# A change to a kernel

A Trainium2 kernel in Tile for eight cores. Each change is traced through the code before it is run; then its result is given, and at the end why.

## The inputs

From the reference program:

~~~python
kernel_name = 'mk_adaln_d1_jaxref_r8_41a9a2'
_drawn_inputs = setup_float32
def setup_float32(seed: int=0):
    np.random.seed(seed)
    _w = jnp.asarray
    def _L0_attn_setup():
        import jax, jax.numpy as jnp
        import numpy as np
        NUM_HEADS = 16
        key = jax.random.key(0)
        k1, k2, k3 = jax.random.split(key, 3)
        B, S, H = (2, 256, 256)
        x = jax.random.normal(k1, (B, S, H), dtype=jnp.float32)
        lim_qkv = (6.0 / (H + 3 * H)) ** 0.5
        lim_out = (6.0 / (H + H)) ** 0.5
        Wqkv = jax.random.uniform(k2, (3 * H, H), jnp.float32, -lim_qkv, lim_qkv)
        bqkv = jnp.zeros((3 * H,), jnp.float32)
        Wout = jax.random.uniform(k3, (H, H), jnp.float32, -lim_out, lim_out)
        bout = jnp.zeros((H,), jnp.float32)
        return {'x': x, 'Wqkv': Wqkv, 'bqkv': bqkv, 'Wout': Wout, 'bout': bout}
    _L0_attn_in = _L0_attn_setup()
    def _L0_ffn_setup():
        import jax, jax.numpy as jnp
        import numpy as np
        E, H, I = (8, 256, 512)
        TOP_K = 1
        B, S = (1, 256)
        key = jax.random.key(0)
        ks = jax.random.split(key, 7)
        std = 0.02
        return {'hidden_states': jax.random.normal(ks[0], (B, S, H), dtype=jnp.float32), 'router_w': jax.random.normal(ks[1], (E, H), dtype=jnp.float32) * std, 'gate_up_proj': jax.random.normal(ks[2], (E, H, 2 * I), dtype=jnp.float32) * std, 'down_proj': jax.random.normal(ks[3], (E, I, H), dtype=jnp.float32) * std, 'shared_gate_w': jax.random.normal(ks[4], (H, I), dtype=jnp.float32) * std, 'shared_up_w': jax.random.normal(ks[5], (H, I), dtype=jnp.float32) * std, 'shared_down_w': jax.random.normal(ks[6], (I, H), dtype=jnp.float32) * std}
    _L0_ffn_in = _L0_ffn_setup()
    _L0_c = _w((lambda *s: np.random.randn(*s).astype(np.float32) * 0.05)(4, 256))
    _L0_wmod = _w((lambda *s: np.random.randn(*s).astype(np.float32) * 0.05)(256, 6 * 256) * 256 ** (-0.5))
    _d = {'L0_attn_x': _L0_attn_in['x'], 'L0_attn_Wqkv': _L0_attn_in['Wqkv'], 'L0_attn_bqkv': _L0_attn_in['bqkv'], 'L0_attn_Wout': _L0_attn_in['Wout'], 'L0_attn_bout': _L0_attn_in['bout'], 'L0_ffn_router_w': _L0_ffn_in['router_w'], 'L0_ffn_gate_up_proj': _L0_ffn_in['gate_up_proj'], 'L0_ffn_down_proj': _L0_ffn_in['down_proj'], 'L0_ffn_shared_gate_w': _L0_ffn_in['shared_gate_w'], 'L0_ffn_shared_up_w': _L0_ffn_in['shared_up_w'], 'L0_ffn_shared_down_w': _L0_ffn_in['shared_down_w'], 'L0_c': _L0_c, 'L0_wmod': _L0_wmod}
    _x0 = _d['L0_attn_x']
    _d['L0_attn_x'] = jax.random.normal(jax.random.fold_in(jax.random.key(0), 1), (4, 512, 256), dtype=_x0.dtype)
    del _x0
    return _d
def setup_float32(seed=0):
    import zlib
    import numpy as np
    out = dict(_drawn_inputs(seed))
    spreads = {'L0_attn_bqkv': (0.0, 0.309), 'L0_attn_bout': (0.0, 0.332)}
    factors = {'L0_ffn_router_w': 8.0,
     'L0_ffn_gate_up_proj': 8.0,
     'L0_ffn_down_proj': 8.0,
     'L0_ffn_shared_gate_w': 8.0,
     'L0_ffn_shared_up_w': 8.0,
     'L0_ffn_shared_down_w': 8.0}
    for name, (base, spread) in spreads.items():
        noise = np.random.default_rng([zlib.crc32(name.encode()), seed]).standard_normal(out[name].shape)
        drawn = base * np.exp(spread * noise) if base else spread * noise
        out[name] = jnp.asarray(drawn.astype(out[name].dtype))
    for name, factor in factors.items():
        out[name] = (out[name] * factor).astype(out[name].dtype)
    return out
def setup_inputs():
    return {k: jnp.asarray(v).astype(jnp.bfloat16) for k, v in setup_float32(0).items()}
~~~

## The kernel

This version passes the check below. Parts that the changes do not touch are left out, as marked.

~~~python
from concourse import bass, mybir
import concourse.tile as tile
from concourse.libnrt import PhysicalAddress, get_dma_mask_from_physical, logical_to_physical_core_id
F32 = mybir.dt.float32
I32 = mybir.dt.int32
BF = mybir.dt.bfloat16
H16 = mybir.dt.float16
ACT = mybir.ActivationFunctionType
ALU = mybir.AluOpType
AX = mybir.AxisListType
ET = mybir.EngineType
SAFE_HI = 1.1420073898156842e26
SAFE_LO = 8.756510762696521e-27
def input_shard_spec():
    b = ("core_a", "core_b")
    return {
        "L0_attn_x": (b, None, None),
        "L0_c": (b, None),
    }
def kernel(tc, ins, outs):
    nc = tc.nc
    x_d = ins["L0_attn_x"]
# ... lines 23 to 35 left out
    V, A, P, G, S = nc.vector, nc.scalar, nc.tensor, nc.gpsimd, nc.sync
    import contextlib
    with contextlib.ExitStack() as st:
        cp = st.enter_context(tc.tile_pool(name="const", bufs=1))
        wp = st.enter_context(tc.tile_pool(name="work", bufs=2))
        ps = st.enter_context(tc.psum_pool(name="ps", bufs=1))
        def big(shape, dt, name):
            return ps.tile(shape, dt, tag="big", bufs=2, name=name)
        def ob(shape, dt, name):
            return ps.tile(shape, dt, tag="ob", bufs=2, name=name)
        def sm(shape, dt, name):
            return ps.tile(shape, dt, tag="sm", bufs=2, name=name)
        def T(shape, dt, name):
            return cp.tile(shape, dt, name=name)
# ... lines 50 to 55 left out
        A.dma_start(out=xt[:, 0:2], in_=xr[:, 0:2])
# ... lines 57 to 59 left out
        wq = T([128, 6, 256], BF, "wq")
# ... lines 61 to 69 left out
        xo = T([128, 2, 256], BF, "xo")
# ... lines 71 to 74 left out
        rw = T([8, 256], BF, "rw")
# ... lines 76 to 117 left out
        G.affine_select(out=idf[:], in_=idf[:], pattern=[[-1, 128]], compare_op=ALU.not_equal, fill=1.0, base=0, channel_multiplier=1)
        G.affine_select(out=mask2[:], in_=mask2[:], pattern=[[1, 2], [2, 64]], compare_op=ALU.is_ge, fill=0.0, base=0, channel_multiplier=-1)
        G.affine_select(out=Mc[:], in_=Mc[:], pattern=[[-16, 8]], compare_op=ALU.is_ge, fill=0.0, base=0, channel_multiplier=1)
        G.affine_select(out=Mc[:], in_=Mc[:], pattern=[[16, 8]], compare_op=ALU.is_ge, fill=0.0, base=15, channel_multiplier=-1)
        PN = [T([128, 16, 128], BF, "PN0"), T([128, 16, 128], BF, "PN1")]
# ... lines 123 to 126 left out
        def pool_consts():
            G.memset(Va[:, :, :, 16:17], 1.0)
            G.memset(PN[0][:, :, 0:64], 0.0)
            G.iota(iota_s[:], pattern=[[256, 8], [1, 64]], base=0, channel_multiplier=0, allow_small_or_imprecise_dtypes=True)
            for hf in range(2):
                G.iota(iota_p[hf * 64:(hf + 1) * 64, :], pattern=[[512, 4]], base=256 * hf, channel_multiplier=1, allow_small_or_imprecise_dtypes=True)
            G.iota(e256[:], pattern=[[2, 8]], base=0, channel_multiplier=0, allow_small_or_imprecise_dtypes=True)
            G.affine_select(out=tri[:], in_=tri[:], pattern=[[1, 128]], compare_op=ALU.is_gt, fill=0.0, base=0, channel_multiplier=-1)
            G.memset(PN[1][:, :, 0:64], 0.0)
        idb = T([128, 128], BF, "idb")
# ... lines 137 to 139 left out
        def keep_warm(p, n):
            for _ in range(n):
                P.matmul(p[:, 0:512], lhsT=warm[:, 0:128], rhs=warm[:], start=True, stop=True)
# ... lines 143 to 145 left out
        for k in range(2):
            P.matmul(pc[:, k:k + 1], lhsT=crow[:, 128 * k:128 * k + 128], rhs=one1[:], start=True, stop=True)
        keep_warm(pwarm, 3)
        par_p = P.partition_id() % 2
        ce = T([128, 2], F32, "ce")
        A.activation(ce[:], pc[:], ACT.Exp, scale=-1.0)
        cr = T([128, 2], F32, "cr")
        scf = T([128, 2], F32, "scf")
# ... lines 154 to 157 left out
        z1 = T([128, 4, 256], H16, "z1")
        hT = T([128, 2, 512], H16, "hT")
        def bn(t):
            V.bn_stats(st1[:, t, :], xt[:, t, :])
        def ag(t):
            V.bn_aggr(mv1[:, t, :], st1[:, t, :])
        def rstd1(hf):
            r = rs1[:, 2 * hf:2 * hf + 2]
            A.activation(r, mv1[:, 2 * hf:2 * hf + 2, 1], ACT.Ln, bias=eps[:])
        def rstd1b(hf):
            r = rs1[:, 2 * hf:2 * hf + 2]
            A.activation(r, r, ACT.Exp, scale=-0.5)
        def ln_z(hf):
            for t in (2 * hf, 2 * hf + 1):
                V.tensor_scalar(z1[:, t, :], xt[:, t, :], mv1[:, t, 0:1], rs1[:, t:t + 1], ALU.subtract, ALU.mult)
        def ln_T(hf):
            pp = []
            for k in range(2):
                p = ob([128, 256], H16, "hTp")
                for i in range(2):
                    P.transpose(p[:, i * 128:(i + 1) * 128], z1[:, 2 * hf + i, k * 128:(k + 1) * 128], idh[:])
                pp.append(p)
            return pp
        def ln_evac(hf, pp):
            sl = slice(256 * hf, 256 * hf + 256)
            V.tensor_scalar(hT[:, 0, sl], pp[0][:], mA[:, 2:3], mA[:, 0:1], ALU.mult, ALU.add)
            if hf:
                V.tensor_scalar(hT[:, 1, sl], pp[1][:], mA[:, 3:4], mA[:, 1:2], ALU.mult, ALU.add)
            else:
                A.activation(hT[:, 1, sl], pp[1][:], ACT.Identity, scale=mA[:, 3:4], bias=mA[:, 1:2])
        def modcols(base, name):
            p = sm([128, 4], F32, name + "_p")
            for i in range(4):
                for k in range(2):
                    P.matmul(p[:, i:i + 1], lhsT=wm[:, k, base + 128 * i: base + 128 * (i + 1)], rhs=schl[:, 0, k:k + 1], start=(k == 0), stop=(k == 1 and i < 2))
                if i >= 2:
                    P.matmul(p[:, i:i + 1], lhsT=ones_b[:], rhs=orow[:, 0:1], start=False, stop=True)
            m = T([128, 4], F32, name)
            A.copy(m[:], p[:])
            return m
        def wtrans(src, j0, name):
            p = sm([128, 2, 256], BF, name)
            for k in range(2):
                for j in range(2):
                    P.transpose(p[:, k, j * 128:(j + 1) * 128], src[:, j0 + j, k * 128:(k + 1) * 128], idb[:])
            return p
        bq16 = T([128, 256], H16, "bq16")
        wqkT = T([128, 2, 2, 256], H16, "wqkT")
        wvT = T([128, 2, 256], H16, "wvT")
        bn(0)
        bn(1)
        V.tensor_scalar(ce[:], ce[:], 1.0, None, ALU.add)
        ag(0)
        ag(1)
        V.reciprocal(cr[:], ce[:])
        rstd1(0)
        rstd1b(0)
        A.copy(Mh[:], Mc[:].unsqueeze(2).to_broadcast([128, 8, 128]))
        V.tensor_tensor(scf[:], pc[:], cr[:], ALU.mult)
        V.tensor_copy(schl[:, 0, :], scf[:])
        ln_z(0)
        V.tensor_tensor(schl[:, 1, :], scf[:], schl[:, 0, :], ALU.subtract)
        mA = modcols(0, "mA")
        ppa = ln_T(0)
        pq = wtrans(wq, 0, "pq")
        pk = wtrans(wq, 2, "pk")
        bn(2)
        ln_evac(0, ppa)
        V.tensor_scalar(wqkT[:, 0], pq[:], 0.25, None, ALU.mult)
        A.copy(wqkT[:, 1], pk[:])
        pxr = ob([128, 528], BF, "pxr")
        for k in range(2):
            for t in range(2):
                P.transpose(pxr[:, 256 * k + 128 * t:256 * k + 128 * t + 128], xo[:, t, k * 128:(k + 1) * 128], idb[:])
        for k in range(2):
            P.transpose(pxr[:, 512 + 8 * k:520 + 8 * k], rw[:, k * 128:(k + 1) * 128], idb[0:8, 0:8])
        xrT = T([128, 528], BF, "xrT")
        G.tensor_scalar(bq16[:], brow[:, 0:256], 0.25, None, ALU.mult)
        bn(3)
        ag(2)
        ag(3)
        pool_consts()
        mask = T([128, 64], BF, "mask")
# ... lines 241 to 243 left out
        KT = [T([128, 2, 256], H16, "KT0"), T([128, 2, 256], H16, "KT1")]
        def q_mm(hf):
            p = sm([128, 2, 128], F32, "qp")
            for g in range(2):
                for k in range(2):
                    own = hT[:, k, 256 * hf:256 * hf + 256].rearrange("p (i two) -> p two i", two=2)[:, bass.ds(par_p, 1)].rearrange("p a i -> p (a i)")
                    P.matmul(p[:, g, :], lhsT=wqkT[:, 0, k, 128 * g:128 * g + 128], rhs=own, start=(k == 0), stop=False)
                P.matmul(p[:, g, :], lhsT=bq16[:, 128 * g:128 * g + 128], rhs=ones_b[:], start=False, stop=True)
            return p
        def k_mm(hf):
            p = sm([128, 2, 256], F32, "kp")
            for g in range(2):
                for k in range(2):
                    P.matmul(p[:, g, :], lhsT=wqkT[:, 1, k, 128 * g:128 * g + 128], rhs=hT[:, k, 256 * hf:256 * hf + 256], start=(k == 0), stop=(k == 1))
            return p
        def v_mm(hf):
            p = sm([128, 2, 256], F32, "vp")
            for i in range(2):
                kb = 2 * hf + i
                for k in range(2):
                    P.matmul(p[:, i, :], lhsT=hT[:, k, kb * 128:(kb + 1) * 128], rhs=wvT[:, k, :], start=(k == 0), stop=(k == 1))
            return p
        def v_evac(hf, p):
            V.tensor_tensor(Va[:, 2 * hf:2 * hf + 2, :, 0:16], p[:].rearrange("p i (h d) -> p i h d", d=16),
                            bv[:].rearrange("p (h d) -> p h d", d=16).unsqueeze(1).to_broadcast([128, 2, 16, 16]), ALU.add)
        def q_expand(hf, g):
            V.tensor_tensor(Qm[hf][:, g], Mh[:], Qc[hf][:, g].unsqueeze(1).to_broadcast([128, 8, 128]), ALU.mult)
        PTs = {}
        def sc_mm(t, kb, g):
            p = big([128, 2, 512], F32, "s")
            kt = KT[kb // 2]
            for i in range(2):
                gg = i if g is None else g
                r = Qm[t][:, gg, :, 64:128] if g is None else Qm[t][:, gg, 4 * i:4 * i + 4, :]
                P.matmul(p[:, i, :], lhsT=kt[:, gg, (kb % 2) * 128:(kb % 2) * 128 + 128], rhs=r, start=True, stop=True)
            return p
        def exp_(t, kb, g, p):
            if g is None:
                A.activation(PN[t][:, :, 64:128], p[:].rearrange("p g (h m) -> p (g h) m", m=64), ACT.Exp)
                return
            pt = PTs[t, kb, g] = T([128, 8, 128], BF, f"PT{t}{kb}{g}")
            A.activation(pt[:], p[:].rearrange("p i (h m) -> p (i h) m", m=128), ACT.Exp)
        def mask_(t, kb, g):
            if g is None:
                v = PN[t][:, :, 64:128]
                V.tensor_tensor(v, v, mask[:].unsqueeze(1).to_broadcast([128, 16, 64]), ALU.mult)
            elif kb == 2 * t:
                v = PTs[t, kb, g][:, :, 0:64]
                V.tensor_tensor(v, v, mask[:].unsqueeze(1).to_broadcast([128, 8, 64]), ALU.mult)
# ... lines 293 to 295 left out
        def pv_mm(t, kb, g):
            hs = range(16) if g is None else range(8 * g, 8 * g + 8)
            us = U1 if t else U0
            for h in hs:
                l = PN[t][:, h, :] if g is None else PTs[t, kb, g][:, h % 8, :]
                P.matmul(O[t][:, 17 * h:17 * h + 17], lhsT=l, rhs=Va[:, kb, h, :], start=((t, kb, g) == us[0] and h == hs[0]), stop=((t, kb, g) == us[-1] and h == hs[-1]))
        sps = {}
        mg = T([128, 10], F32, "mg")
        mB, gv = mg[:, 0:4], mg[:, 4:10]
        gs = T([128, 4], F32, "gs")
        gcol = T([128, 4], F32, "gcol")
# ... lines 307 to 310 left out
        wos = T([128, 2, 256], H16, "wos")
        woT = T([128, 2, 256], H16, "woT")
        sdg = T([128, 4, 256], BF, "sdg")
        srow = T([128, 512], H16, "srow")
        wr = T([128, 2, 16], F32, "wr")
        w2 = T([128, 2, 8], F32, "w2")
        c8 = T([128, 8], F32, "c8")
        wosF = T([128, 2, 256], F32, "wosF")
        Mw = T([128, 2, 8], F32, "Mw")
        xoTf = T([128, 2, 256], F32, "xoTf")
        lgt = T([128, 2, 8], F32, "lgt")
        atTf = T([128, 2, 2, 128], F32, "atTf")
        def m_wr():
            for k in range(2):
                G.tensor_scalar(wr[:, k, 0:8], xrT[:, 512 + 8 * k:520 + 8 * k], mB[:, 2 + k:3 + k], None, ALU.mult)
                G.tensor_scalar(wr[:, k, 8:16], xrT[:, 512 + 8 * k:520 + 8 * k], mB[:, k:k + 1], None, ALU.mult)
        def m_xoT():
            for k in range(2):
                G.tensor_scalar(xoTf[:, k], xrT[:, 256 * k:256 * k + 256], gv[:, 4 + k:5 + k], None, ALU.add)
        def m_w2():
            p = sm([128, 16], F32, "pcl")
            for k in range(2):
                P.matmul(p[:], lhsT=ones_f[:], rhs=wr[:, k], start=(k == 0), stop=(k == 1))
            for k in range(2):
                V.scalar_tensor_tensor(w2[:, k], p[:, 0:8], -1.0 / 256.0, wr[:, k, 0:8], ALU.mult, ALU.add)
            V.tensor_copy(c8[:], p[:, 8:16])
        def m_M():
            p = sm([128, 2, 8], F32, "pM")
            for k in range(2):
                for j in range(2):
                    P.matmul(p[:, k], lhsT=wosF[:, j, 128 * k:128 * k + 128], rhs=w2[:, j], start=(j == 0), stop=(j == 1))
            V.tensor_copy(Mw[:], p[:])
        sbr, cbr = srow[:, 0:256], srow[:, 256:512]
        def m_gates():
            p = big([128, 10], F32, "pgm")
            for i in range(4):
                for k in range(2):
                    P.matmul(p[:, i:i + 1], lhsT=wm[:, k, 768 + 128 * i:896 + 128 * i], rhs=schl[:, 0, k:k + 1], start=(k == 0), stop=(k == 1 and i < 2))
                if i >= 2:
                    P.matmul(p[:, i:i + 1], lhsT=ones_b[:], rhs=orow[:, 0:1], start=False, stop=True)
            for j in range(4):
                base = (512, 640, 1280, 1408)[j]
                n = 0
                for a in range(2):
                    for k in range(2):
                        P.matmul(p[:, 4 + j:5 + j], lhsT=wm[:, k, base:base + 128], rhs=schl[:, a, k:k + 1], start=(n == 0), stop=(n == 3))
                        n += 1
            for j in range(2):
                P.matmul(p[:, 8 + j:9 + j], lhsT=bor[:, 128 * j:128 * j + 128], rhs=ones_b[:, 0:1], start=True, stop=True)
            return p
        def m_gates2(p):
            V.tensor_copy(mg[:], p[:])
        def m_gates3():
            G.tensor_scalar(gs[:], gv[:, 0:4], 0.0, 2.0, ALU.is_ge, ALU.mult)
            G.tensor_scalar(gs[:], gs[:], -1.0, None, ALU.add)
            G.tensor_tensor(gcol[:], gv[:, 0:4], gs[:], ALU.mult)
            G.tensor_scalar(gcol[:], gcol[:], 0.25, None, ALU.max)
            G.tensor_tensor(gcol[:], gcol[:], gs[:], ALU.mult)
            G.tensor_tensor(gv[:, 4:6], gv[:, 4:6], gcol[:, 0:2], ALU.mult)
            m_wr()
            for j in range(2):
                G.tensor_scalar(wos[:, j], wo[:, j], gcol[:, j:j + 1], None, ALU.mult)
            m_xoT()
            for j in range(2):
                G.tensor_scalar(dbo[:, j], idh[:], gv[:, 4 + j:5 + j], None, ALU.mult)
            for j in range(4):
                G.tensor_scalar(dmb[:, j], idh[:], mB[:, j:j + 1], None, ALU.mult)
            for j in range(2):
                G.tensor_scalar(dgb[:, j], idh[:], gcol[:, 2 + j:3 + j], None, ALU.mult)
        def m_gb():
            p = sm([128, 256], F32, "pgb")
            for j in range(2):
                P.matmul(p[:, 128 * j:128 * j + 128], lhsT=ones_h[:], rhs=dgb[:, j], start=True, stop=True)
            return p
        def m_gb2(p):
            A.copy(gb[:], p[:])
        def m_sdg():
            G.tensor_tensor(sdg[:], sdn[:], gb[:].unsqueeze(1).to_broadcast([128, 4, 256]), ALU.mult)
        def m_rows():
            p = sm([128, 512], F32, "prow")
            for j in range(4):
                P.matmul(p[:, 128 * j:128 * j + 128], lhsT=ones_h[:], rhs=dmb[:, j], start=True, stop=True)
            return p
        def m_wo():
            p = sm([128, 2, 256], H16, "pw")
            for k in range(2):
                for j in range(2):
                    P.transpose(p[:, k, j * 128:(j + 1) * 128], wos[:, j, k * 128:(k + 1) * 128], idh[:])
            V.tensor_copy(woT[:], p[:])
        x1 = T([128, 2, 256], F32, "x1")
        h2 = T([128, 2, 256], BF, "h2")
        h2T = T([128, 2, 256], BF, "h2T")
# ... lines 403 to 405 left out
        at = T([128, 2, 16, 16], H16, "at")
        atT = T([128, 2, 2, 128], H16, "atT")
        z2 = T([128, 2, 256], H16, "z2")
        h2a = T([128, 2, 256], H16, "h2a")
        mv = T([128, 2, 2], F32, "mv")
        s2 = T([128, 2, 6], F32, "s2")
        rs = T([128, 2], F32, "rs")
        pst = {}
        def p_norm(t):
            o = O[t][:, 0:272].rearrange("p (h d) -> p h d", d=17)
            V.reciprocal(rcp[:, t], o[:, :, 16])
            V.tensor_tensor(at[:, t], o[:, :, 0:16], rcp[:, t].unsqueeze(2).to_broadcast([128, 16, 16]), ALU.mult)
        def p_tr(t, pool):
            pt = pool([128, 2, 128], H16, "atTp")
            for k in range(2):
                P.transpose(pt[:, k, :], at[:, t].rearrange("p h d -> p (h d)")[:, k * 128:(k + 1) * 128], idh[:])
            V.tensor_copy(atT[:, t], pt[:])
            A.copy(atTf[:, t], pt[:])
        def p_res(t, pool):
            px = pool([128, 256], F32, "px")
            pst["px", t] = px
            P.matmul(px[:], lhsT=idb[:], rhs=xo[:, t, :], start=True, stop=False)
            for j in range(2):
                P.matmul(px[:, 128 * j:128 * j + 128], lhsT=ones_h[:], rhs=dbo[:, j], start=False, stop=False)
        def p_out(t):
            px = pst["px", t]
            for k in range(2):
                P.matmul(px[:], lhsT=atT[:, t, k, :], rhs=woT[:, k, :], start=False, stop=(k == 1))
        def p_st(t):
            V.bn_stats(s2[:, t], pst["px", t][:])
            V.bn_aggr(mv[:, t], s2[:, t])
        def p_rs(t):
            A.activation(rs[:, t:t + 1], mv[:, t, 1:2], ACT.Ln, bias=eps[:])
            A.activation(rs[:, t:t + 1], rs[:, t:t + 1], ACT.Exp, scale=-0.5)
        def p_z2(t):
            px = pst["px", t]
            V.tensor_scalar(z2[:, t], px[:], mv[:, t, 0:1], rs[:, t:t + 1], ALU.subtract, ALU.mult)
        def p_h2(t):
            p_h2a(t)
            V.tensor_tensor(h2[:, t, :], h2a[:, t], sbr, ALU.add)
        def p_h2a(t):
            V.tensor_tensor(h2a[:, t], z2[:, t], cbr, ALU.mult)
        def p_x1(t):
            A.copy(x1[:, t, :], pst["px", t][:])
        def p_hT(t, pool):
            p = pool([128, 2, 128], BF, "h2Tp")
            for k in range(2):
                P.transpose(p[:, k, :], h2[:, t, k * 128:(k + 1) * 128], idb[:])
            A.copy(h2T[:, :, t * 128:(t + 1) * 128], p[:])
        def p_lg(t):
            pl = sm([128, 8], F32, "pl")
            pst["pl", t] = pl
            for k in range(2):
                P.matmul(pl[:], lhsT=xoTf[:, k, t * 128:(t + 1) * 128], rhs=w2[:, k, :], start=(k == 0), stop=False)
            for k in range(2):
                P.matmul(pl[:], lhsT=atTf[:, t, k, :], rhs=Mw[:, k, :], start=False, stop=(k == 1))
        def p_logit(t):
            V.scalar_tensor_tensor(lgt[:, t], pst["pl", t][:], rs[:, t:t + 1], c8[:], ALU.mult, ALU.add)
        def p_max(t):
            V.tensor_reduce(lgm[:, t:t + 1], lgt[:, t], AX.X, ALU.max)
        def p_oh(t):
            V.tensor_scalar(oh[:, t, :], lgt[:, t], lgm[:, t:t + 1], None, ALU.is_ge)
        sid = T([128, 2], F32, "sid")
        srk = T([128, 2, 8], F32, "srk")
        sc = T([128, 2], F32, "sc")
        D = T([128, 2, 512], BF, "D")
        sidb = T([128, 2, 128], H16, "sidb")
        def rank(t):
            p = sm([128, 8], F32, "pcs")
            if t:
                P.matmul(p[:], lhsT=ones_b[:], rhs=oh[:, 0, :], start=True, stop=False)
            P.matmul(p[:], lhsT=ones_h[:], rhs=e256[:], start=(t == 0), stop=False)
            P.matmul(p[:], lhsT=tri[:], rhs=oh[:, t, :], start=False, stop=True)
            V.scalar_tensor_tensor(srk[:, t], p[:], 0.0, oh[:, t], ALU.add, ALU.mult, accum_out=sid[:, t:t + 1])
        def score(t):
            A.activation(sc[:, t:t + 1], lgm[:, t:t + 1], ACT.Tanh, scale=0.5)
        def score2(t):
            V.tensor_scalar(sc[:, t:t + 1], sc[:, t:t + 1], 0.5, 0.5, ALU.mult, ALU.add)
        def mkD(t):
            V.tensor_scalar(D[:, t, :], iota_s[:].rearrange("p e r -> p (e r)"), sid[:, t:t + 1], sc[:, t:t + 1], ALU.is_equal, ALU.mult)
        O = [ob([128, 512], F32, "O0"), ob([128, 512], F32, "O1")]
        qp = q_mm(0)
        kp = k_mm(0)
        rstd1(1)
        A.copy(Qc[0][:, 0], qp[:, 0])
        rstd1b(1)
        A.copy(Qc[0][:, 1], qp[:, 1])
        A.copy(KT[0][:], kp[:])
        A.copy(xrT[:], pxr[:])
        q_expand(0, 0)
        sps[0] = sc_mm(*units[0])
        exp_(*units[0], sps[0])
        ln_z(1)
        ppb = ln_T(1)
        gp = m_gates()
        q_expand(0, 1)
        ln_evac(1, ppb)
        m_gates2(gp)
        sps[1] = sc_mm(*units[1])
        qp1 = q_mm(1)
        V.tensor_copy(Qc[1][:], qp1[:])
        keep = {}
        def ex(u):
            exp_(*units[u], sps[u])
        def sc_(u):
            sps[u] = sc_mm(*units[u])
        def pv_(u):
            pv_mm(*units[u])
        def mk(u):
            mask_(*units[u])
        m_gates3()
        sc_(2)
        pv = wtrans(wq, 4, "pv")
        q_expand(1, 0)
        mk(0)
        q_expand(1, 1)
        V.tensor_copy(wvT[:], pv[:])
        kp = k_mm(1)
        ex(1)
        sc_(3)
        V.tensor_copy(KT[1][:], kp[:])
        mk(1)
        vp = v_mm(0)
        ex(2)
        sc_(4)
        v_evac(0, vp)
        ex(3)
        sc_(5)
        mk(2)
        pv_(0)
        pv_(1)
        vp = v_mm(1)
        ex(4)
        sc_(6)
        pv_(2)
        p_norm(0)
        v_evac(1, vp)
        pv_(3)
        m_wo()
        m_w2()
        ex(5)
        sc_(7)
        mk(5)
        p_tr(0, sm)
        pv_(4)
        ex(6)
        sc_(8)
        mk(6)
        pv_(5)
        p_res(0, ob)
        p_out(0)
        p_st(0)
        ex(7)
        sc_(9)
        mk(7)
        pv_(6)
        V.tensor_copy(wosF[:], wos[:])
        m_M()
        ex(8)
        pv_(7)
        pr = m_rows()
        ex(9)
        p_rs(0)
        p_lg(0)
        pv_(8)
        A.copy(srow[:], pr[:])
        pv_(9)
        pg = big([128, 4, 256], F32, "pg")
        pu = big([128, 4, 256], F32, "pu")
        def sh_gu(w, p, t, fs=range(4)):
            sl = slice(t * 128, (t + 1) * 128)
            for f in fs:
                for k in range(2):
                    P.matmul(p[:, f, sl], lhsT=sgu[:, k, w, f * 128:(f + 1) * 128], rhs=h2T[:, k, sl], start=(k == 0), stop=(k == 1))
        sact = T([128, 4, 256], BF, "sact")
        sil = T([128, 4, 256], BF, "sil")
        xs = T([128, 2, 512], BF, "xs")
        wsc = T([128, 1], F32, "wsc")
# ... lines 584 to 589 left out
        G.tensor_scalar(fa[:], rc32, SAFE_LO, None, ALU.is_ge)
        G.tensor_scalar(fc[:], rc32, SAFE_HI, None, ALU.is_le)
        G.tensor_tensor(fa[:], fa[:], fc[:], ALU.mult)
        G.tensor_scalar(fb[:, 0:32], fa[:], -1.0, 1.0, ALU.mult, ALU.add)
        p_logit(0)
        p_z2(0)
        p_res(1, ob)
        p_tr(1, sm)
        p_max(0)
        p_h2a(0)
        A.activation(wsc[:], lgm[:, 0:1], ACT.Exp, scale=-1.0)
        p_oh(0)
        p_out(1)
        V.tensor_tensor(h2[:, 0, :], h2a[:, 0], sbr, ALU.add)
        p_hT(0, sm)
        p_st(1)
        p_rs(1)
        A.preload_act_table_set("silu_and_others")
        rank(0)
        p_lg(1)
        V.tensor_scalar(wsc[:], wsc[:], 1.0, None, ALU.add)
        sh_gu(0, pg, 0)
        sh_gu(1, pu, 0)
        V.reciprocal(sc[:, 0:1], wsc[:])
        mkD(0)
        p_logit(1)
        p_z2(1)
        p_max(1)
        p_h2a(1)
        p_oh(1)
        V.tensor_tensor(h2[:, 1, :], h2a[:, 1], sbr, ALU.add)
        p_x1(0)
        score(1)
        rank(1)
        p_hT(1, sm)
        score2(1)
        mkD(1)
        p_x1(1)
        gbp = m_gb()
        pxs = [ob([128, 512], F32, "pxs0"), ob([128, 512], F32, "pxs1")]
        for t in range(2):
            for k in range(2):
                P.matmul(pxs[k][:], lhsT=h2[:, t, k * 128:(k + 1) * 128], rhs=D[:, t, :], start=(t == 0), stop=(t == 1))
            if t == 0:
                sh_gu(0, pg, 1)
        sh_gu(1, pu, 1)
        for t in range(2):
            sl_ = slice(128 * t, 128 * t + 128)
            A.activation(sil[:, :, sl_], pg[:, :, sl_], ACT.Silu)
        V.tensor_tensor(sact[:, :, 0:128], sil[:, :, 0:128], pu[:, :, 0:128], ALU.mult)
        for c in range(2):
            V.tensor_copy(xs[:, 0, 256 * c:256 * c + 256], pxs[0][:, 256 * c:256 * c + 256])
            A.copy(xs[:, 1, 256 * c:256 * c + 256], pxs[1][:, 256 * c:256 * c + 256])
        V.tensor_copy(fi[:], sid[:])
        V.tensor_tensor(sact[:, :, 128:256], sil[:, :, 128:256], pu[:, :, 128:256], ALU.mult)
        V.tensor_scalar(fi[:], fi[:], 192, None, ALU.bitwise_and)
        V.tensor_copy(sidb[:], sid[:].unsqueeze(2).to_broadcast([128, 2, 128]))
        V.tensor_copy(fb[:, 32:34], fi[:])
        m_gb2(gbp)
        srf = T([128, 256], F32, "srf")
        DT = T([128, 4, 256], BF, "DT")
        def mkDT(pr_):
            G.tensor_scalar(DT[:, pr_, :], srf[:], iota_p[:, pr_:pr_ + 1], None, ALU.is_equal)
        Y = [ob([128, 256], F32, "Y0"), ob([128, 256], F32, "Y1")]
        act = T([128, 8, 4, 64], BF, "act")
        ysb = T([128, 4, 256], BF, "ysb")
        def ex_gu(pr_):
            p = big([128, 2, 8, 64], F32, "eg")
            for i in range(2):
                e = 2 * pr_ + i
                for f in range(8):
                    for k in range(2):
                        P.matmul(p[:, i, f, :], lhsT=gu[:, e, k, f * 128:(f + 1) * 128], rhs=xs[:, k, 64 * e:64 * e + 64], start=(k == 0), stop=(k == 1))
            sl = wp.tile([128, 2, 4, 64], BF, name="sl")
            n = 2 if pr_ == 3 else 1
            for i in range(n):
                A.activation(sl[:, i:i + 3 - n], p[:, i:i + 3 - n, 0:4, :], ACT.Silu)
            for i in range(n):
                V.tensor_tensor(act[:, 2 * pr_ + i:2 * pr_ + i + 3 - n], sl[:, i:i + 3 - n], p[:, i:i + 3 - n, 4:8, :], ALU.mult)
        def ex_dn(pr_):
            py = sm([128, 256], F32, "py")
            for i in range(2):
                e = 2 * pr_ + i
                for f in range(4):
                    P.matmul(py[64 * i:64 * i + 64, :], lhsT=act[:, e, f, :], rhs=dn[:, e, f, :], start=(f == 0), stop=(f == 3), tile_position=(0, 64 * i))
            V.tensor_tensor(ysb[:, pr_, :], py[:], gb[:], ALU.mult)
        def ex_sc(pr_):
            for t in range(2):
                ex_sc1(pr_, t)
        def ex_sc1(pr_, t):
            P.matmul(Y[t][:], lhsT=DT[:, pr_, t * 128:(t + 1) * 128], rhs=ysb[:, pr_, :], start=False, stop=(pr_ == 3))
        ex_gu(0)
        psr = sm([128, 2, 128], F32, "psr")
        for t in range(2):
            P.matmul(psr[:, t, :], lhsT=sidb[:, t, :], rhs=idh[:], start=True, stop=True)
        A.copy(srf[:], psr[:].rearrange("p t i -> p (t i)"))
        pfl = sm([1, 34], F32, "pfl")
        P.matmul(pfl[:], lhsT=ones_b[:, 0:1], rhs=fb[:], start=True, stop=True)
        ffl = T([1, 1], F32, "ffl")
        flag_t = T([1, 1], I32, "flag_t")
        m_sdg()
        for pr_ in range(4):
            mkDT(pr_)
        ex_gu(1)
        for t in range(2):
            for f in range(4):
                P.matmul(Y[t][:], lhsT=sact[:, f, t * 128:(t + 1) * 128], rhs=sdg[:, f, :], start=(f == 0), stop=False)
        V.tensor_reduce(ffl[:], pfl[:], AX.X, ALU.add)
        ex_gu(2)
        V.tensor_copy(flag_t[:], ffl[:])
        ex_dn(0)
        ex_dn(1)
        flag = nc.values_load(flag_t[:], min_val=0, max_val=1 << 20, skip_runtime_bounds_check_because="a count")
        ex_gu(3)
        ex_sc(0)
        ex_sc(1)
# ... lines 706 to 710 left out
        def slow():
# ... lines 712 to 720 left out
            for t in range(2):
                for h in range(16):
                    g = h // 8
                    p = big([128, 512], F32, "ss")
                    for kb in range(2):
                        P.matmul(p[:, 256 * kb:256 * kb + 256], lhsT=Qm[t][:, g, h % 8, :], rhs=KT[kb][:, g, :], start=True, stop=True)
                    V.tensor_tensor(sm_s[:], p[:], mneg[:, t, bass.ds(par_v, 1), :].rearrange("p a k -> p (a k)"), ALU.add)
                    V.tensor_reduce(sm_m[:], sm_s[:], AX.X, ALU.max)
                    V.tensor_scalar(sm_m[:], sm_m[:], -1.0, None, ALU.mult)
                    A.activation(sm_p[:], sm_s[:], ACT.Exp, bias=sm_m[:])
                    pt = sm([128, 4, 128], BF, "st")
                    for kb in range(4):
                        P.transpose(pt[:, kb, :], sm_p[:, 128 * kb:128 * kb + 128], idb[:])
                    V.tensor_copy(sm_t[:], pt[:])
                    po = sm([128, 17], F32, "so")
                    for kb in range(4):
                        P.matmul(po[:], lhsT=sm_t[:, kb, :], rhs=Va[:, kb, h, :], start=(kb == 0), stop=(kb == 3))
                    V.reciprocal(sm_r[:], po[:, 16:17])
                    V.tensor_scalar(at[:, t, h, :], po[:, 0:16], sm_r[:], None, ALU.mult)
            for t in range(2):
                p_tr(t, sm)
                p_res(t, big)
                p_out(t)
                p_st(t)
                p_rs(t)
                p_lg(t)
                p_logit(t)
                p_max(t)
                p_oh(t)
                p_z2(t)
                p_h2(t)
                p_x1(t)
                p_hT(t, sm)
                score(t)
                score2(t)
# ... lines 756 to 761 left out
            for e in range(9):
                if e < 8:
                    px_ = sm([128, 2, 256], F32, "dpx")
                    for t in range(2):
                        V.tensor_scalar(de[:], oh[:, t, :], sc[:, t:t + 1], None, ALU.mult)
                        V.tensor_scalar(dg[:], idf[:], de[:, e:e + 1], None, ALU.mult)
                        for k in range(2):
                            P.matmul(px_[:, k, 128 * t:128 * t + 128], lhsT=h2[:, t, k * 128:(k + 1) * 128], rhs=dg[:], start=True, stop=True)
                    V.tensor_copy(dx[:], px_[:])
                x_, wd = (dx, dn[:, e]) if e < 8 else (h2T, sdn[:])
                ph = [big([128, 4, 256], F32, "dpg"), big([128, 4, 256], F32, "dpu")]
                for w in range(2):
                    for f in range(4):
                        for k in range(2):
                            wl = gu[:, e, k, 512 * w + 128 * f:512 * w + 128 * f + 128] if e < 8 else sgu[:, k, w, 128 * f:128 * f + 128]
                            P.matmul(ph[w][:, f, :], lhsT=wl, rhs=x_[:, k, :], start=(k == 0), stop=(k == 1))
                A.activation(ds_[:], ph[0][:], ACT.Silu)
# ... lines 779 to 796 left out
                def phys(lg):
                    return logical_to_physical_core_id(lg, arm.node_id_4, trn_type="TRN2")
# ... lines 799 to 812 left out
~~~

## The check

Each version is built for the chip and then run in the instruction-level simulator with its race detector on. The run must end, and the outputs must be finite and agree with the reference within bounds. A version can fail by a data race, a semaphore race, a deadlock, NaN or inf, wrong values, a read of memory that it has not written, or a refusal by the build. The simulator fills memory that was never written with NaN and refuses most reads of bytes that still belong to an earlier tile. Tile gives a tile its slot at its first write; tiles of one tag take their slots in the order in which the code first writes them, while other ready work may be reordered; a deadlock over slots is found when the kernel is built.

## Change 1, to the kernel above

~~~diff
--- before.py
+++ after.py
@@ -181,10 +181,7 @@
         def ln_evac(hf, pp):
             sl = slice(256 * hf, 256 * hf + 256)
             V.tensor_scalar(hT[:, 0, sl], pp[0][:], mA[:, 2:3], mA[:, 0:1], ALU.mult, ALU.add)
-            if hf:
-                V.tensor_scalar(hT[:, 1, sl], pp[1][:], mA[:, 3:4], mA[:, 1:2], ALU.mult, ALU.add)
-            else:
-                A.activation(hT[:, 1, sl], pp[1][:], ACT.Identity, scale=mA[:, 3:4], bias=mA[:, 1:2])
+            A.activation(hT[:, 1, sl], pp[1][:], ACT.Identity, scale=mA[:, 3:4], bias=mA[:, 1:2])
         def modcols(base, name):
             p = sm([128, 4], F32, name + "_p")
             for i in range(4):
@@ -225,13 +222,6 @@
         ln_evac(0, ppa)
         V.tensor_scalar(wqkT[:, 0], pq[:], 0.25, None, ALU.mult)
         A.copy(wqkT[:, 1], pk[:])
-        pxr = ob([128, 528], BF, "pxr")
-        for k in range(2):
-            for t in range(2):
-                P.transpose(pxr[:, 256 * k + 128 * t:256 * k + 128 * t + 128], xo[:, t, k * 128:(k + 1) * 128], idb[:])
-        for k in range(2):
-            P.transpose(pxr[:, 512 + 8 * k:520 + 8 * k], rw[:, k * 128:(k + 1) * 128], idb[0:8, 0:8])
-        xrT = T([128, 528], BF, "xrT")
         G.tensor_scalar(bq16[:], brow[:, 0:256], 0.25, None, ALU.mult)
         bn(3)
         ag(2)
@@ -320,13 +310,23 @@
         xoTf = T([128, 2, 256], F32, "xoTf")
         lgt = T([128, 2, 8], F32, "lgt")
         atTf = T([128, 2, 2, 128], F32, "atTf")
+        rwT = T([128, 2, 8], F32, "rwT")
+        def m_rw():
+            p = sm([128, 2, 8], BF, "pr")
+            for k in range(2):
+                P.transpose(p[:, k, :], rw[:, k * 128:(k + 1) * 128], idb[0:8, 0:8])
+            V.tensor_copy(rwT[:], p[:])
         def m_wr():
             for k in range(2):
-                G.tensor_scalar(wr[:, k, 0:8], xrT[:, 512 + 8 * k:520 + 8 * k], mB[:, 2 + k:3 + k], None, ALU.mult)
-                G.tensor_scalar(wr[:, k, 8:16], xrT[:, 512 + 8 * k:520 + 8 * k], mB[:, k:k + 1], None, ALU.mult)
+                G.tensor_scalar(wr[:, k, 0:8], rwT[:, k], mB[:, 2 + k:3 + k], None, ALU.mult)
+                G.tensor_scalar(wr[:, k, 8:16], rwT[:, k], mB[:, k:k + 1], None, ALU.mult)
         def m_xoT():
-            for k in range(2):
-                G.tensor_scalar(xoTf[:, k], xrT[:, 256 * k:256 * k + 256], gv[:, 4 + k:5 + k], None, ALU.add)
+            p = sm([128, 2, 256], BF, "pxr")
+            for k in range(2):
+                for t in range(2):
+                    P.transpose(p[:, k, 128 * t:128 * t + 128], xo[:, t, k * 128:(k + 1) * 128], idb[:])
+            for k in range(2):
+                V.tensor_scalar(xoTf[:, k], p[:, k], gv[:, 4 + k:5 + k], None, ALU.add)
         def m_w2():
             p = sm([128, 16], F32, "pcl")
             for k in range(2):
@@ -359,7 +359,7 @@
                 P.matmul(p[:, 8 + j:9 + j], lhsT=bor[:, 128 * j:128 * j + 128], rhs=ones_b[:, 0:1], start=True, stop=True)
             return p
         def m_gates2(p):
-            V.tensor_copy(mg[:], p[:])
+            A.copy(mg[:], p[:])
         def m_gates3():
             G.tensor_scalar(gs[:], gv[:, 0:4], 0.0, 2.0, ALU.is_ge, ALU.mult)
             G.tensor_scalar(gs[:], gs[:], -1.0, None, ALU.add)
@@ -367,10 +367,9 @@
             G.tensor_scalar(gcol[:], gcol[:], 0.25, None, ALU.max)
             G.tensor_tensor(gcol[:], gcol[:], gs[:], ALU.mult)
             G.tensor_tensor(gv[:, 4:6], gv[:, 4:6], gcol[:, 0:2], ALU.mult)
-            m_wr()
             for j in range(2):
                 G.tensor_scalar(wos[:, j], wo[:, j], gcol[:, j:j + 1], None, ALU.mult)
-            m_xoT()
+            m_wr()
             for j in range(2):
                 G.tensor_scalar(dbo[:, j], idh[:], gv[:, 4 + j:5 + j], None, ALU.mult)
             for j in range(4):
@@ -420,47 +419,52 @@
             for k in range(2):
                 P.transpose(pt[:, k, :], at[:, t].rearrange("p h d -> p (h d)")[:, k * 128:(k + 1) * 128], idh[:])
             V.tensor_copy(atT[:, t], pt[:])
-            A.copy(atTf[:, t], pt[:])
-        def p_res(t, pool):
-            px = pool([128, 256], F32, "px")
+            if t:
+                A.copy(atTf[:, t], pt[:])
+            else:
+                G.tensor_copy(atTf[:, t], atT[:, t])
+        def p_res(t, px, first=True):
             pst["px", t] = px
-            P.matmul(px[:], lhsT=idb[:], rhs=xo[:, t, :], start=True, stop=False)
+            P.matmul(px, lhsT=idb[:], rhs=xo[:, t, :], start=first, stop=False)
             for j in range(2):
                 P.matmul(px[:, 128 * j:128 * j + 128], lhsT=ones_h[:], rhs=dbo[:, j], start=False, stop=False)
         def p_out(t):
             px = pst["px", t]
             for k in range(2):
-                P.matmul(px[:], lhsT=atT[:, t, k, :], rhs=woT[:, k, :], start=False, stop=(k == 1))
+                P.matmul(px, lhsT=atT[:, t, k, :], rhs=woT[:, k, :], start=False, stop=(k == 1))
         def p_st(t):
-            V.bn_stats(s2[:, t], pst["px", t][:])
+            V.bn_stats(s2[:, t], pst["px", t])
             V.bn_aggr(mv[:, t], s2[:, t])
         def p_rs(t):
             A.activation(rs[:, t:t + 1], mv[:, t, 1:2], ACT.Ln, bias=eps[:])
             A.activation(rs[:, t:t + 1], rs[:, t:t + 1], ACT.Exp, scale=-0.5)
         def p_z2(t):
             px = pst["px", t]
-            V.tensor_scalar(z2[:, t], px[:], mv[:, t, 0:1], rs[:, t:t + 1], ALU.subtract, ALU.mult)
+            V.tensor_scalar(z2[:, t], px, mv[:, t, 0:1], rs[:, t:t + 1], ALU.subtract, ALU.mult)
         def p_h2(t):
             p_h2a(t)
             V.tensor_tensor(h2[:, t, :], h2a[:, t], sbr, ALU.add)
         def p_h2a(t):
             V.tensor_tensor(h2a[:, t], z2[:, t], cbr, ALU.mult)
         def p_x1(t):
-            A.copy(x1[:, t, :], pst["px", t][:])
+            A.copy(x1[:, t, :], pst["px", t])
         def p_hT(t, pool):
             p = pool([128, 2, 128], BF, "h2Tp")
             for k in range(2):
                 P.transpose(p[:, k, :], h2[:, t, k * 128:(k + 1) * 128], idb[:])
             A.copy(h2T[:, :, t * 128:(t + 1) * 128], p[:])
         def p_lg(t):
-            pl = sm([128, 8], F32, "pl")
+            p_lgx(t, sm([128, 8], F32, "pl")[:], True)
+            p_lga(t)
+        def p_lgx(t, pl, first):
             pst["pl", t] = pl
             for k in range(2):
-                P.matmul(pl[:], lhsT=xoTf[:, k, t * 128:(t + 1) * 128], rhs=w2[:, k, :], start=(k == 0), stop=False)
-            for k in range(2):
-                P.matmul(pl[:], lhsT=atTf[:, t, k, :], rhs=Mw[:, k, :], start=False, stop=(k == 1))
+                P.matmul(pl, lhsT=xoTf[:, k, t * 128:(t + 1) * 128], rhs=w2[:, k, :], start=(first and k == 0), stop=False)
+        def p_lga(t):
+            for k in range(2):
+                P.matmul(pst["pl", t], lhsT=atTf[:, t, k, :], rhs=Mw[:, k, :], start=False, stop=(k == 1))
         def p_logit(t):
-            V.scalar_tensor_tensor(lgt[:, t], pst["pl", t][:], rs[:, t:t + 1], c8[:], ALU.mult, ALU.add)
+            V.scalar_tensor_tensor(lgt[:, t], pst["pl", t], rs[:, t:t + 1], c8[:], ALU.mult, ALU.add)
         def p_max(t):
             V.tensor_reduce(lgm[:, t:t + 1], lgt[:, t], AX.X, ALU.max)
         def p_oh(t):
@@ -491,16 +495,15 @@
         rstd1b(1)
         A.copy(Qc[0][:, 1], qp[:, 1])
         A.copy(KT[0][:], kp[:])
-        A.copy(xrT[:], pxr[:])
         q_expand(0, 0)
+        gp = m_gates()
+        m_gates2(gp)
         sps[0] = sc_mm(*units[0])
         exp_(*units[0], sps[0])
         ln_z(1)
         ppb = ln_T(1)
-        gp = m_gates()
         q_expand(0, 1)
         ln_evac(1, ppb)
-        m_gates2(gp)
         sps[1] = sc_mm(*units[1])
         qp1 = q_mm(1)
         V.tensor_copy(Qc[1][:], qp1[:])
@@ -514,61 +517,71 @@
         def mk(u):
             mask_(*units[u])
         m_gates3()
+        q_expand(1, 0)
         sc_(2)
-        pv = wtrans(wq, 4, "pv")
-        q_expand(1, 0)
-        mk(0)
+        kp = k_mm(1)
         q_expand(1, 1)
-        V.tensor_copy(wvT[:], pv[:])
-        kp = k_mm(1)
         ex(1)
         sc_(3)
         V.tensor_copy(KT[1][:], kp[:])
-        mk(1)
-        vp = v_mm(0)
+        pv = wtrans(wq, 4, "pv")
+        V.tensor_copy(wvT[:], pv[:])
+        mk(0)
         ex(2)
         sc_(4)
+        vp = v_mm(0)
+        m_rw()
+        mk(1)
         v_evac(0, vp)
         ex(3)
         sc_(5)
         mk(2)
         pv_(0)
         pv_(1)
+        ex(4)
+        m_gates3()
+        sc_(6)
         vp = v_mm(1)
-        ex(4)
-        sc_(6)
         pv_(2)
         p_norm(0)
         v_evac(1, vp)
         pv_(3)
-        m_wo()
-        m_w2()
         ex(5)
         sc_(7)
+        m_wo()
         mk(5)
         p_tr(0, sm)
         pv_(4)
         ex(6)
         sc_(8)
         mk(6)
+        px = ob([128, 2, 256], F32, "px")
+        pst["px", 0], pst["px", 1] = px[:, 0], px[:, 1]
+        p_res(0, px[:, 0])
+        p_out(0)
         pv_(5)
-        p_res(0, ob)
-        p_out(0)
         p_st(0)
+        m_w2()
         ex(7)
         sc_(9)
         mk(7)
         pv_(6)
+        m_xoT()
         V.tensor_copy(wosF[:], wos[:])
+        ex(8)
         m_M()
-        ex(8)
         pv_(7)
         pr = m_rows()
+        p_lgx(0, O[1][:, 288:296], False)
+        p_lgx(1, O[1][:, 296:304], False)
+        p_lga(0)
         ex(9)
         p_rs(0)
-        p_lg(0)
         pv_(8)
         A.copy(srow[:], pr[:])
+        gbp = m_gb()
+        m_gb2(gbp)
+        p_res(1, px[:, 1], False)
         pv_(9)
         pg = big([128, 4, 256], F32, "pg")
         pu = big([128, 4, 256], F32, "pu")
@@ -593,7 +606,6 @@
         G.tensor_scalar(fb[:, 0:32], fa[:], -1.0, 1.0, ALU.mult, ALU.add)
         p_logit(0)
         p_z2(0)
-        p_res(1, ob)
         p_tr(1, sm)
         p_max(0)
         p_h2a(0)
@@ -601,12 +613,13 @@
         p_oh(0)
         p_out(1)
         V.tensor_tensor(h2[:, 0, :], h2a[:, 0], sbr, ALU.add)
+        p_x1(0)
         p_hT(0, sm)
         p_st(1)
         p_rs(1)
         A.preload_act_table_set("silu_and_others")
+        p_lga(1)
         rank(0)
-        p_lg(1)
         V.tensor_scalar(wsc[:], wsc[:], 1.0, None, ALU.add)
         sh_gu(0, pg, 0)
         sh_gu(1, pu, 0)
@@ -618,14 +631,12 @@
         p_h2a(1)
         p_oh(1)
         V.tensor_tensor(h2[:, 1, :], h2a[:, 1], sbr, ALU.add)
-        p_x1(0)
         score(1)
         rank(1)
         p_hT(1, sm)
         score2(1)
         mkD(1)
         p_x1(1)
-        gbp = m_gb()
         pxs = [ob([128, 512], F32, "pxs0"), ob([128, 512], F32, "pxs1")]
         for t in range(2):
             for k in range(2):
@@ -636,16 +647,14 @@
         for t in range(2):
             sl_ = slice(128 * t, 128 * t + 128)
             A.activation(sil[:, :, sl_], pg[:, :, sl_], ACT.Silu)
-        V.tensor_tensor(sact[:, :, 0:128], sil[:, :, 0:128], pu[:, :, 0:128], ALU.mult)
         for c in range(2):
             V.tensor_copy(xs[:, 0, 256 * c:256 * c + 256], pxs[0][:, 256 * c:256 * c + 256])
             A.copy(xs[:, 1, 256 * c:256 * c + 256], pxs[1][:, 256 * c:256 * c + 256])
         V.tensor_copy(fi[:], sid[:])
-        V.tensor_tensor(sact[:, :, 128:256], sil[:, :, 128:256], pu[:, :, 128:256], ALU.mult)
+        V.tensor_tensor(sact[:], sil[:], pu[:], ALU.mult)
         V.tensor_scalar(fi[:], fi[:], 192, None, ALU.bitwise_and)
         V.tensor_copy(sidb[:], sid[:].unsqueeze(2).to_broadcast([128, 2, 128]))
         V.tensor_copy(fb[:, 32:34], fi[:])
-        m_gb2(gbp)
         srf = T([128, 256], F32, "srf")
         DT = T([128, 4, 256], BF, "DT")
         def mkDT(pr_):
@@ -687,6 +696,7 @@
         P.matmul(pfl[:], lhsT=ones_b[:, 0:1], rhs=fb[:], start=True, stop=True)
         ffl = T([1, 1], F32, "ffl")
         flag_t = T([1, 1], I32, "flag_t")
+        V.tensor_reduce(ffl[:], pfl[:], AX.X, ALU.add)
         m_sdg()
         for pr_ in range(4):
             mkDT(pr_)
@@ -694,9 +704,8 @@
         for t in range(2):
             for f in range(4):
                 P.matmul(Y[t][:], lhsT=sact[:, f, t * 128:(t + 1) * 128], rhs=sdg[:, f, :], start=(f == 0), stop=False)
-        V.tensor_reduce(ffl[:], pfl[:], AX.X, ALU.add)
+        V.tensor_copy(flag_t[:], ffl[:])
         ex_gu(2)
-        V.tensor_copy(flag_t[:], ffl[:])
         ex_dn(0)
         ex_dn(1)
         flag = nc.values_load(flag_t[:], min_val=0, max_val=1 << 20, skip_runtime_bounds_check_because="a count")
@@ -739,7 +748,7 @@
                     V.tensor_scalar(at[:, t, h, :], po[:, 0:16], sm_r[:], None, ALU.mult)
             for t in range(2):
                 p_tr(t, sm)
-                p_res(t, big)
+                p_res(t, big([128, 256], F32, "spx")[:])
                 p_out(t)
                 p_st(t)
                 p_rs(t)
~~~

### Trace

1. Hunks in order.
 - `ln_evac`: the second half always goes to ScalarE.
 - The `pxr`/`xrT` block goes: one `ob` tile fewer.
 - New `rwT` (128×2×8 F32) and `m_rw`, which uses an `sm` tile. `m_wr` reads `rwT`. `m_xoT` transposes into an `sm` tile and evacuates on VectorE.
 - `m_gates2` moves to ScalarE.
 - `m_gates3` loses `m_xoT`, and `m_wr` moves after `wos`.
 - `p_tr` copies `atTf` for t=0 on GpSimd. `p_res` takes an AP and `first`. `p_lg` splits into `p_lgx` and `p_lga`.
 - `m_gates` moves before `sc_mm(*units[0])`, and `A.copy(xrT...)` goes.
 - The main schedule is reordered. `px` becomes one `ob` tile for both t, the logits sit in `O[1][:, 288:304]`, and `gbp` moves earlier.
 - The tail has reorderings of `p_x1`, `sact`, `ffl` and `flag_t`. The slow path passes a `big` tile.

2. `ln_evac(1, ppb)`: `A.activation(hT[:, 1, sl], pp[1][:], ACT.Identity, ...)` is the form that hf=0 already used. Scale and bias are [128,1] SBUF columns of `mA`, and ScalarE may read 2-byte PSUM. Legal.

3. Do the `ob` slots still rotate? The writes run: hTp, hTp (hf 0), hTp, hTp (hf 1), O0, O1 at the first `pv_` of each, then `px`, then `pxs0`, `pxs1`, then `Y0`, `Y1`. `px` is [128,2,256] F32 = 2048 bytes, one bank. It takes O0's slot, which `p_norm(0)` finishes with before `px` is written. `pxs0` takes O1's slot, whose last readers are `p_logit(0)` and `p_logit(1)` and O1's normalisation (partly left out). `pxs1` takes that of `px`, whose last reader is `p_x1(1)`, written before `pxs`. No cycle appears.

4. Do the two groups in `px` survive? `p_res(0, px[:, 0])` issues `start=True` on columns 0..255, which clears the whole bank's bits. `p_res(1, px[:, 1], False)` comes later on TensorE with `start=False` on columns 256..511. The Trainium skill's page "PSUM — Partial Sum Buffer" says that a matmul without `first_mm` overwrites where the bit is clear and adds where it is set. So the `xo` matmul overwrites, and the `dbo` and `atT` matmuls add. No second `start=True` touches the bank. By these bits the groups hold.

5. The logits: `p_lgx(0, O[1][:, 288:296], False)` writes columns 288..295, and `p_lgx(1, ...)` writes 296..303. The pv columns end at 17·15+17 = 272, so there is no overlap. The `start=True` of O[1] belongs to `us[0]` of U1; `units` and `U1` are left out. If that unit is among `pv_(0)`..`pv_(7)`, the bits are clear at the first `p_lgx`: k=0 overwrites and k=1 adds. `p_lga` adds again. Plausible, though the order of units is not printed.

6. Now `rwT`, a new name: who writes it before its first read? The only writer is `V.tensor_copy(rwT[:], p[:])` in `m_rw`. The only readers are the two lines of `m_wr`, such as `G.tensor_scalar(wr[:, k, 0:8], rwT[:, k], mB[:, 2 + k:3 + k], None, ALU.mult)`. `m_wr` is called only inside `m_gates3`. Where is `m_gates3` called?

7. The diff of the schedule keeps `m_gates3()` as an unchanged context line after the definition of `mk`, directly before `+        q_expand(1, 0)`. It also adds `+        m_gates3()` after `ex(4)`. No minus line removes the first. So the call runs twice.

8. Trace of the first call. Program order is `V.tensor_copy(Qc[1][:], qp1[:])`, the small defs, `m_gates3()`, and only later `ex(2)`, `sc_(4)`, `vp = v_mm(0)`, `m_rw()`. During the first call `m_wr` with k=0 reads `rwT[:, 0]` (8 F32 values, 32 bytes per partition), and k=1 reads `rwT[:, 1]`. No write of `rwT` has been traced at that point. Tile derives dependencies from the accesses recorded so far, so `m_rw`'s later write becomes a writer that must follow this read. It cannot supply it. `rwT` comes from `T(...)`, which only allocates. So the read meets bytes that nothing has written, on every schedule.

9. Does the second call heal it? `wr` is rewritten after `m_rw`, so the NaN in `wr` itself would be replaced before `m_w2`. But the check counts the unwritten read itself as a fault. Since a slot is given only at the first write, the read does not even have a slot behind it when it is traced.

10. The second call also has a value consequence. `G.tensor_tensor(gv[:, 4:6], gv[:, 4:6], gcol[:, 0:2], ALU.mult)` is in place. `gcol` is recomputed from `gv[:, 0:4]`, which is unchanged, so it comes out the same. After call one `gv[:, 4:6]` = bout·gate, and after call two bout·gate². `dbo` and `xoTf` (from `m_xoT`, later) use the squared form. `bout` has spread 0.332 and is not zero, while `wosF` carries the gate once and `gcol` magnitudes are mostly near 0.25. The bias of the residual is therefore off by about a factor of four: finite but wrong, and a second fault behind the first.

11. Remaining places, briefly. `m_rw`'s `p` is BF in `sm`, written by transposes with 8 columns per k: even, aligned pairs. The `sm` order kp, pv, vp, pr, vp: each evacuation stands before the tile two ahead needs its slot (`v_evac(0, vp)` precedes the second `v_mm`). That closes.
 - `m_xoT` evacuates with `V.tensor_scalar` from PSUM with one tensor input, which is legal.
 - `G.tensor_copy(atTf[:, t], atT[:, t])` is SBUF to SBUF, so the rule that GpSimd cannot reach PSUM is kept.
 - `m_gb` reads `dgb`, written by `m_gates3` beforehand, and `m_gb2` writes `gb` before `m_sdg` and `ex_dn`.
 - `ffl` is reduced after the `pfl` matmul is written, and `flag_t` follows `ffl`.
 - The slow path is partly left out. Its printed `p_res(t, big(...)[:])` uses the default `first=True`, and `p_lg` passes `True`. Sound.

12. Weighing. The shared banks hold by the bits. The duplicate `m_gates3()` is certain: its first call makes `m_wr` read `rwT` before `m_rw` writes it, whatever the schedule. The doubled `gcol` factor in `gv[:, 4:6]` would give wrong values, but it is met only later. The forecast is failure by the read of the never-written `rwT`, with a small share for its showing as a build refusal or as wrong values.

Verdict before the run: it reads memory that it has not written, or goes out of bounds (chance of passing: 3 in 100).

### Result

The version read memory that it had not written, or went out of bounds.

~~~text
concourse.bass_interp.WorkerFailure: Worker process crashed during simulation: 1 (exit code 1), 2 (exit code 1), 3 (exit code 1), 4 (exit code 1), 5 (exit code 1), 6 (exit code 1), 7 (exit code 1), 8 (exit code 1)
Worker 1 raised RuntimeError: Attempt to read data for sbuf tensor rwT_301 (id: 79) accessed memory that's uninitialized
(The other workers' errors are in this exception's `raised`, and on stderr.)
~~~

## Why change 1 failed

Another version passed the same check. Against the failing version:

~~~diff
--- before.py
+++ after.py
@@ -516,6 +516,7 @@
             pv_mm(*units[u])
         def mk(u):
             mask_(*units[u])
+        m_rw()
         m_gates3()
         q_expand(1, 0)
         sc_(2)
@@ -530,7 +531,6 @@
         ex(2)
         sc_(4)
         vp = v_mm(0)
-        m_rw()
         mk(1)
         v_evac(0, vp)
         ex(3)
@@ -539,7 +539,6 @@
         pv_(0)
         pv_(1)
         ex(4)
-        m_gates3()
         sc_(6)
         vp = v_mm(1)
         pv_(2)
@@ -572,17 +571,16 @@
         m_M()
         pv_(7)
         pr = m_rows()
-        p_lgx(0, O[1][:, 288:296], False)
-        p_lgx(1, O[1][:, 296:304], False)
-        p_lga(0)
+        p_lg(0)
         ex(9)
         p_rs(0)
         pv_(8)
         A.copy(srow[:], pr[:])
         gbp = m_gb()
         m_gb2(gbp)
-        p_res(1, px[:, 1], False)
+        p_res(1, px[:, 1])
         pv_(9)
+        p_lgx(1, O[1][:, 288:296], True)
         pg = big([128, 4, 256], F32, "pg")
         pu = big([128, 4, 256], F32, "pu")
         def sh_gu(w, p, t, fs=range(4)):
~~~

In the failing version `m_gates3()` stands unchanged after the definition of `mk`, and a second `m_gates3()` is added after `ex(4)`. The first call runs `m_wr`, whose `G.tensor_scalar(wr[:, k, 0:8], rwT[:, k], ...)` reads `rwT`. Its only writer, `V.tensor_copy(rwT[:], p[:])` in `m_rw`, comes later, after `vp = v_mm(0)`. No write precedes the read, so no dependency can supply the data, and the message names `rwT` as uninitialized. The rule comes from the message and the stated check.

In the kernel before the change, `A.copy(xrT[:], pxr[:])` stood before `m_gates3()`, so the same operation had a written operand.

Hunk 1 puts `m_rw()` directly before the first `m_gates3()`. Hunk 2 removes the late `m_rw()`. Hunk 1 is the cure, since the writer now precedes the reader. Hunk 3 removes the second `m_gates3()`, leaving one call; it cures the in-place double scaling of `gv[:, 4:6]`, not the reported read. Hunk 4 changes where the logits accumulate and with which `start` flags, and starts `px[:, 1]` with `start=True`; it changes no access of `rwT`.

By the code, a chip would lose nothing through the reported read: the second call recomputes `wr` after `m_rw` and before `m_w2`, its only reader. The doubled call itself would give a chip wrong values (not run).

The trace in hindsight. The forecast was right. Steps 6 to 8 decided it: one writer of `rwT`, one reading function, and a first `m_gates3()` before `m_rw()`.

Step 9's remark that the read has no "slot behind it" is a guess; the message shows only that the program was built and simulated, with `rwT` reported uninitialized. Step 10's second fault recounts: `bout·gcol` against `bout·gcol²`, a factor of four at magnitude 0.25 (not run); the passing version calls `m_gates3()` once and does not have it. Step 3's finding that no cycle of slots appears is borne out, since a deadlock over slots is found when the kernel is built and this version was simulated. Neither run settles the `start=False` accumulations of steps 4 and 5: the failing run stopped at the read of `rwT`, and hunk 4 takes them out of the passing version. Step 5 rests besides on `units` and `U1`, which are left out.

To carry over. When a change gives an operand a new buffer and a new producer, find every call that reads it, unchanged context lines included, and check that the producer is called before the first. An added call with no matching removal may run a helper that updates in place twice.
